# A change to a kernel

A Trainium2 kernel in raw Bass. Each change is traced through the code before it is run; then its result is given, and at the end why.

## The inputs

From the reference program:

~~~python
kernel_name = 'mk_flamingo_gated_d4_seqx_r8_118cc3'
~~~

The reference program's inputs, by name, type and shape:

~~~text
x: float32 [32, 64, 128]
ctx_768: float32 [32, 64, 96]
g_xattn: float32 [4]
g_ffn: float32 [4]
L0_xattn_W_d2v: float32 [128, 96]
L0_xattn_b_d2v: float32 [128]
L0_xattn_W_img: float32 [128, 128]
L0_xattn_b_img: float32 [128]
L0_xattn_W_txt: float32 [128, 128]
L0_xattn_b_txt: float32 [128]
L0_xattn_W_att0: float32 [64, 128]
L0_xattn_b_att0: float32 [64]
L0_xattn_W_att1: float32 [64, 128]
L0_xattn_b_att1: float32 [64]
L0_xattn_W_f1: float32 [512, 256]
L0_xattn_b_f1: float32 [512]
L0_xattn_W_f2: float32 [128, 512]
L0_xattn_b_f2: float32 [128]
L0_ffn_w_gate: float32 [384, 128]
L0_ffn_w_up: float32 [384, 128]
L0_ffn_w_down: float32 [128, 384]
L1_xattn_W_Q: float32 [128, 128]
L1_xattn_W_K: float32 [96, 128]
L1_xattn_W_V: float32 [96, 128]
L1_xattn_W_O: float32 [128, 128]
L1_xattn_ln_lat_g: float32 [128]
L1_xattn_ln_lat_b: float32 [128]
L1_xattn_ln_in_g: float32 [96]
L1_xattn_ln_in_b: float32 [96]
L1_ffn_switch_w: float32 [128, 8]
L1_ffn_switch_b: float32 [8]
L1_ffn_w1: float32 [8, 128, 512]
L1_ffn_b1: float32 [8, 512]
L1_ffn_w2: float32 [8, 512, 128]
L1_ffn_b2: float32 [8, 128]
L2_xattn_Wq: float32 [128, 128]
L2_xattn_bq: float32 [128]
L2_xattn_Wk: float32 [96, 128]
L2_xattn_bk: float32 [128]
L2_xattn_Wv: float32 [96, 128]
L2_xattn_bv: float32 [128]
L2_xattn_Wo: float32 [128, 128]
L2_xattn_bo: float32 [128]
L2_ffn_ln1_g: float32 [128]
L2_ffn_ln1_b: float32 [128]
L2_ffn_attn_w: float32 [128, 128]
L2_ffn_ln2_g: float32 [128]
L2_ffn_ln2_b: float32 [128]
L2_ffn_gate_w: float32 [8, 128]
L2_ffn_gate_proj: float32 [8, 512, 128]
L2_ffn_up_proj: float32 [8, 512, 128]
L2_ffn_down_proj: float32 [8, 128, 512]
L3_xattn_Wq: float32 [128, 1024]
L3_xattn_Wk: float32 [96, 1024]
L3_xattn_Wv: float32 [96, 1024]
L3_xattn_Wo: float32 [1024, 128]
L3_xattn_bo: float32 [128]
L3_ffn_gate_w: float32 [128, 8]
L3_ffn_gate_b: float32 [8]
L3_ffn_w1: float32 [8, 128, 512]
L3_ffn_b1: float32 [8, 512]
L3_ffn_w2: float32 [8, 512, 128]
L3_ffn_b2: float32 [8, 128]
~~~

## The kernel

This version passes the check below. Parts that the changes do not touch are left out, as marked.

~~~python
from contextlib import ExitStack
import numpy as np
import concourse.bass as bass
from concourse import mybir
F32 = mybir.dt.float32
BF16 = mybir.dt.bfloat16
I32 = mybir.dt.int32
U32 = mybir.dt.uint32
ALU = mybir.AluOpType
ACT = mybir.ActivationFunctionType
AX = mybir.AxisListType
RED = bass.bass_isa.ReduceOp
P = 128
B, S, D, C = 32, 64, 128, 96
T = B * S
NT = T // P
NG = B // 4
GT = 4 * S
CH = 512
NC = T // CH
E = 8
F = 512
NF = F // P
I0 = 384
NI = I0 // P
BLK = 32
EPS = 1e-5
TABLE = 14080
ARENA = TABLE + 3 * E * F
MAGIC = 1.5 * 2.0 ** 23
TOPK = {1: 1, 2: 2, 3: 2}
NQ = {l: -(-(TOPK[l] * NT + E - 1) // 4) * 4 for l in TOPK}
QB = {l: sum(NQ[m] for m in TOPK if m < l) for l in TOPK}
HMM = {1: 1, 2: 2, 3: 1}
HB = {l: sum(NQ[m] * HMM[m] for m in TOPK if m < l) for l in TOPK}
KB = {l: sum(TOPK[m] for m in TOPK if m < l) for l in TOPK}
GB = {l: NG * (l - 1) for l in TOPK}
UB = {l: 4 * GB[l] for l in TOPK}
WE = {1: 2 * F + D + NF, 2: 3 * F, 3: 2 * F + D + NF}
UNITS = 4
LAYERS = 4
class Own:
    def __init__(self, eng, sem, default):
        self.eng, self.sem, self.default = eng, sem, default
        self.base, self.n, self.pending = {}, {}, []
    def __call__(self, ins, name=None, by=1):
        name = name or self.default
        ins.then_inc(self.sem(name), by)
        self.add(name, by)
        return ins
    def add(self, name, by):
        self.n[name] = self.n.get(name, 0) + by
        if name not in self.pending:
            self.pending.append(name)
    def wait(self):
        for name in self.pending:
            self.eng.wait_ge(self.sem(name), self.base.get(name, 0) + self.n[name])
        self.pending = []
    def enter(self, i, steps):
        self.outer, self.steps = dict(self.n), steps
        for name, k in steps.items():
            self.base[name] = self.n.get(name, 0) + i * k
            self.n[name] = 0
    def leave(self, turns):
        for name, k in self.steps.items():
            assert self.n[name] == k, (name, self.n[name], k)
            self.n[name] = self.outer.get(name, 0) + turns * k
        self.base, self.pending = {}, list(self.steps)
def flamingo_kernel(nc, a, out, last=8):
    ctx = ExitStack()
    with ctx:
        def sb(name, shape, dt=F32):
            return ctx.enter_context(nc.sbuf_tensor(name, shape, dt))
        sems = {}
        def sem(name):
            if name not in sems:
                sems[name] = ctx.enter_context(nc.semaphore(name))
            return sems[name]
        ps = ctx.enter_context(nc.psum_tensor("ps", [P, 8, CH], F32))
        ident = sb("ident", [P, P])
        identb = sb("identb", [P, P], BF16)
        ones = sb("ones", [1, P])
        headmask = {1: sb("headmask1", [P, 2]), 2: sb("headmask2", [P, 4])}
        gates = sb("gates", [P, 8])
        invcount = sb("invcount", [P, 7])
        before = sb("before", [P, P], BF16)
        onesb = sb("onesb", [P, P], BF16)
        zero = sb("zero", [P, D])
        tile_i = sb("tile_i", [1, max(NQ.values())], I32)
        tile_f = sb("tile_f", [1, max(NQ.values())])
        rank = sb("rank", [P, E])
        x = sb("x", [P, NT, D])
        xh = sb("xh", [P, NT, D])
        xnT = sb("xnT", [P, T])
        ctxT = sb("ctxT", [C, T])
        ctxnT = sb("ctxnT", [C, T])
        bst = sb("bst", [P, NT, 6])
        mv = sb("mv", [P, NT, 2])
        st1 = sb("st1", [P, NT])
        st2 = sb("st2", [P, NT])
        rstd = sb("rstd", [P, NT])
        rstd2 = sb("rstd2", [P, NT])
        arena = sb("arena", [P, ARENA])
        def view(lo, n, p=P):
            return arena[0:p, lo:lo + n]
        W0 = [("d2v", 0, 96), ("img", 96, 128), ("txt", 224, 128), ("att0", 352, 128), ("att1", 480, 128),
              ("f1", 608, 1024), ("f2", 1632, 512)]
        COUNT0 = [P * C, P * P, P * P, P * P, P * P, 512 * 256, 512 * P]
        w0 = sb("w0", [P, 2144])
        q0 = sb("q0", [P, 2144], BF16)
        q0T = sb("q0T", [P, 17, P], BF16)
        wsum = sb("wsum", [P, 7])
        wtot = sb("wtot", [P, 7])
        wscale = sb("wscale", [P, 7])
        whalf = sb("whalf", [P, 7])
        wnhalf = sb("wnhalf", [P, 7])
        bias0 = sb("bias0", [P, 9])
        batt = sb("batt", [P, 2, P])
        bf2 = sb("bf2", [P, P])
        amax = sb("amax", [P, 16])
        amaxp = sb("amaxp", [P, 1])
        amaxg = sb("amaxg", [P, 1])
        iscale = sb("iscale", [P, 1])
        irecip = sb("irecip", [P, 1])
        oscale = sb("oscale", [P, 4])
        wff = sb("wff", [P, 9, P])
        wffs = sb("wffs", [P, 36])
        wffr = sb("wffr", [P, 36])
        wffT = sb("wffT", [P, 9, P])
        WIN = {1: P, 2: P, 3: 1024}
        HEADS = {1: 8, 2: 16, 3: 16}
        wq = {l: sb(f"wq{l}", [P, WIN[l]]) for l in (1, 2, 3)}
        wk = {l: sb(f"wk{l}", [C, WIN[l]]) for l in (1, 2, 3)}
        wv = {l: sb(f"wv{l}", [C, WIN[l]]) for l in (1, 2, 3)}
        wo = {1: sb("wo1", [P, 1, P]), 2: sb("wo2", [P, 1, P]), 3: sb("wo3", [P, 8, P])}
        bqk = sb("bqk", [P, 2])
        rows = sb("rows", [1, 3, P])
        lng = sb("lng", [P, 8])
        gw = {1: sb("gw1", [P, E]), 2: sb("gw2", [P, E]), 3: sb("gw3", [P, E])}
        gwn = sb("gwn", [E, P])
        gb = sb("gb", [1, 2, E])
        attw = sb("attw", [P, P])
        attwT = sb("attwT", [P, P])
        lg = sb("lg", [P, NT, E])
        oh1 = sb("oh1", [P, NT, E])
        oh2 = sb("oh2", [P, NT, E])
        ohb = sb("ohb", [P, NT * E], BF16)
        tmpe = sb("tmpe", [P, NT, E])
        tiles_a = sb("tiles_a", [P, 2 * E])
        tiles_b = sb("tiles_b", [P, 2 * E])
        firstrow = sb("firstrow", [P, E])
        rowf = sb("rowf", [P, NT])
        row = sb("row", [P, 2, NT], U32)
        reached = sb("reached", [1, max(NQ.values()), E])
        expert_f = sb("expert_f", [1, max(NQ.values())])
        expert_of = sb("expert_of", [1, max(NQ.values())], I32)
        v1 = sb("v1", [P, NT])
        v2 = sb("v2", [P, NT])
        v3 = sb("v3", [P, NT])
        sorted_x = nc.dram_tensor("sorted_x", (max(NQ.values()) * P, D), F32, kind="Internal").ap()
        sorted_y = nc.dram_tensor("sorted_y", (max(NQ.values()) * P, D), F32, kind="Internal").ap()
        loads = {}
        N_PAR = {}
        block = ctx.enter_context(nc.Block())
        def table(l):
            return view(TABLE, E * WE[l]).rearrange("p (e n) -> p e n", e=E)
        hT = view(0, 1024).rearrange("p (u f t) -> p u f t", u=2, f=NF)
        sg = view(1024, 1024).rearrange("p (u t) -> p u t", u=2)
        xq = view(2048, 512).rearrange("p (s d) -> p s d", s=4)
        xqT = view(2560, 256).rearrange("p (u t) -> p u t", u=2)
        wst = view(2816, 4 * 3 * F).rearrange("p (s n) -> p s n", s=4)
        yall = view(8960, max(NQ.values()) * D).rearrange("p (q d) -> p q d", d=D)
        ytok = view(8960, 2 * NT * D).rearrange("p (k j d) -> p k j d", k=2, d=D)
        hres = view(0, 2048).rearrange("p (j d) -> p j d", d=D)
        @block.sync
        def _(sp):
            def load(dst, src, s):
                loads[s.name] = loads.get(s.name, 0) + 1
                sp.dma_start(dst, src, allow_slow_non_contiguous=True).then_inc(s, 16)
            xr = a["x"].rearrange("b s d -> (b s) d").rearrange("(j p) d -> p j d", p=P)
            cr = a["ctx_768"].rearrange("b s d -> (b s) d").rearrange("(j p) d -> p j d", p=P)
            load(x[:, :, :], xr, sem("loaded_x"))
            load(view(0, NT * C).rearrange("p (j d) -> p j d", d=C), cr, sem("loaded_ctx"))
            w = sem("loaded_w0")
            load(w0[:, 0:96], a["L0_xattn_W_d2v"], w)
            load(w0[:, 96:224], a["L0_xattn_W_img"], w)
            load(w0[:, 224:352], a["L0_xattn_W_txt"], w)
            for i, nm in enumerate(("L0_xattn_W_att0", "L0_xattn_W_att1")):
                for h in range(2):
                    load(w0[64 * h:64 * h + 64, 352 + 128 * i:480 + 128 * i], a[nm], w)
            load(w0[:, 608:1632].rearrange("p (c n) -> p c n", c=4),
                 a["L0_xattn_W_f1"].rearrange("(c p) n -> p c n", p=P), w)
            load(w0[:, 1632:2144], a["L0_xattn_W_f2"], w)
            def col(v):
                return v.rearrange("(p o) -> p o", o=1)
            for i, nm in enumerate(("b_d2v", "b_img", "b_txt")):
                load(bias0[:, i:i + 1], col(a["L0_xattn_" + nm]), w)
            for i, nm in enumerate(("L0_xattn_b_att0", "L0_xattn_b_att1")):
                for h in range(2):
                    load(bias0[64 * h:64 * h + 64, 3 + i:4 + i], col(a[nm]), w)
                    load(batt[:, i, 64 * h:64 * h + 64], a[nm].rearrange("(o n) -> o n", o=1).partition_broadcast(P), w)
            load(bias0[:, 5:9], a["L0_xattn_b_f1"].rearrange("(f p) -> p f", p=P), w)
            load(bf2[:, :], a["L0_xattn_b_f2"].rearrange("(o n) -> o n", o=1).partition_broadcast(P), w)
            load(gates[:, 0:4], a["g_xattn"].rearrange("(o n) -> o n", o=1).partition_broadcast(P), w)
            load(gates[:, 4:8], a["g_ffn"].rearrange("(o n) -> o n", o=1).partition_broadcast(P), w)
            for i, nm in enumerate(("w_gate", "w_up")):
                load(wff[:, 3 * i:3 * i + 3, :], a["L0_ffn_" + nm].rearrange("(c p) n -> p c n", p=P), sem("loaded_wff"))
            load(wff[:, 6:9, :], a["L0_ffn_w_down"].rearrange("p (c n) -> p c n", c=3), sem("loaded_wff"))
            r = sem("loaded_rest")
# ... lines 210 to 239 left out
            for l in (1, 2, 3):
                if last < 2 * l + 2:
                    continue
                t, par = table(l), sem("loaded_experts")
# ... lines 244 to 263 left out
                def load_tile(i, s_):
                    rows_ = sorted_x[bass.ds((4 * i + s_) * P, P), :] if not isinstance(i, int) else \
                        sorted_x[(4 * i + s_) * P:(4 * i + s_ + 1) * P, :]
                    sp.dma_start(xq[:, s_, :], rows_).then_inc(sem(f"xq_loaded{s_}"), 16)
                def store_tiles(i):
                    sp.wait_ge(sem("y_taken"), QB[l] + 4 * i + 6)
                    if isinstance(i, int):
                        dst, src = sorted_y[4 * i * P:4 * (i + 1) * P, :], yall[:, 4 * i:4 * i + 4, :]
                    else:
                        dst, src = sorted_y[bass.ds(i * 4 * P, 4 * P), :], yall[:, bass.ds(4 * i, 4), :]
                    sp.dma_start(dst.rearrange("(q p) d -> p q d", p=P), src).then_inc(sem("y_stored"), 16)
# ... lines 275 to 315 left out
        NSUB = {1: 2, 2: 4}
# ... lines 317 to 344 left out
        SCALE = {0: 128.0 ** -0.5, 1: 0.25, 2: 8.0 ** -0.5, 3: 0.125}
        CLAMP = 10000.0 / SCALE[2]
        SQRTS = {"one": 1, "two": 2, "both": 2}
        norms = []
        plan = [("one", "ctx"), ("one", "x")]
        if last >= 2: plan += [("one", "x")]
        if last >= 3: plan += [("two", "x")]
        if last >= 4: plan += [("one", "x")]
        if last >= 5: plan += [("one", "x")]
        if last >= 6: plan += [("both", "x"), ("one", "h")]
        if last >= 7: plan += [("one", "x")]
        if last >= 8: plan += [("one", "x")]
        sq_before = [sum(SQRTS[k] for k, _ in plan[:i]) for i in range(len(plan) + 1)]
        @block.gpsimd
        def _(g):
# ... lines 360 to 377 left out
            own.wait()
            own(g.tensor_copy(identb[:, :], ident[:, :]), "constants")
            def sum_rows():
                g.wait_ge(sem("wsum_ready"), 1)
                g.partition_all_reduce(wtot[:, :], wsum[:, :], P, RED.add).then_inc(sem("wtot_ready"), 1)
            sum_rows()
            n_max = 6 + (5 if last >= 2 else 0)
            for k in range(n_max):
                g.wait_ge(sem("amaxp_ready"), k + 1)
                g.partition_all_reduce(amaxg[:, :], amaxp[:, :], P, RED.max).then_inc(sem("amaxg_ready"), 1)
            for l in (1, 2, 3):
                if last < 2 * l + 1:
                    continue
                src = ctxnT if l == 1 else ctxT
# ... lines 392 to 395 left out
                with g.Fori(0, NG) as i:
                    g.wait_ge(sem(f"v_mm_{l}"), 4 * i + 4 if l == 3 else i + 1)
                    g.tensor_copy(ctxs[:, :], src[:, bass.ds(i * GT, GT)]).then_inc(sem("ctx_staged"), 1)
                if last < 2 * l + 2:
                    continue
                if l == 1:
# ... lines 402 to 413 left out
        def _(v):
            own = Own(v, sem, "vec_own")
            k_norm = [0]
            k_max = [0]
            def normalise(src, width, kind, outs, then=None):
# ... lines 419 to 423 left out
                own.wait()
                k = sq_before[k_norm[0]]
                v.tensor_scalar(st1[:, :], mv[:, :, 1], EPS, None, ALU.add).then_inc(sem("var_ready"), 1)
                v.wait_ge(sem("sd_ready"), k + 1)
                own(v.reciprocal(rstd[:, :], st2[:, :]))
                own.wait()
                last_r = rstd
                if kind != "one":
# ... lines 432 to 435 left out
                    v.tensor_scalar(st1[:, :], rstd2[:, :], EPS, None, ALU.add).then_inc(sem("var_ready"), 1)
                    v.wait_ge(sem("sd_ready"), k + 2)
                    own(v.reciprocal(rstd2[:, :], st2[:, :]))
                    own.wait()
# ... lines 440 to 442 left out
                for j in range(NT):
# ... lines 444 to 446 left out
                    v.tensor_scalar(outs[0][:, j, :], src[:, j, :], mv[:, j, 0:1], last_r[:, j:j + 1],
                                    ALU.subtract, ALU.mult).then_inc(sem("norm_ready"), 1)
                k_norm[0] += 1
            def scale_from(parts, floor, levels):
                own.wait()
                v.tensor_reduce(amaxp[:, :], parts, AX.X, ALU.max, apply_absolute_value=True).then_inc(sem("amaxp_ready"), 1)
                k_max[0] += 1
                v.wait_ge(sem("amaxg_ready"), k_max[0])
                if floor == 1e-8:
                    own(v.tensor_scalar(iscale[:, :], amaxg[:, :], floor, 1.0 / levels, ALU.max, ALU.mult))
                else:
                    own(v.tensor_scalar(iscale[:, :], amaxg[:, :], 1.0 / levels, floor, ALU.mult, ALU.max))
                own.wait()
                own(v.reciprocal(irecip[:, :], iscale[:, :]))
                own.wait()
            def quantise(dst, src, scratch):
                own(v.tensor_scalar(scratch, src, irecip[:, 0:1], MAGIC, ALU.mult, ALU.add))
                own.wait()
                own(v.tensor_scalar(dst, scratch, MAGIC, None, ALU.subtract))
            def out_scale(i, w):
                own(v.tensor_tensor(oscale[:, i:i + 1], iscale[:, :], wscale[:, w:w + 1], ALU.mult))
# ... lines 468 to 527 left out
            def chunk_maxima(buf, name, base=0, n=NC):
                for c in range(n):
                    v.wait_ge(sem(name), base + c + 1)
                    own(v.tensor_reduce(amax[:, c:c + 1], buf(c), AX.X, ALU.max, apply_absolute_value=True))
# ... lines 532 to 609 left out
            def add_tiles(name, scalar, banks=(0, 1), base=0):
                for c in range(NC):
                    v.wait_ge(sem(name), c + 1)
                    own(v.scalar_tensor_tensor(x[:, 4 * c:4 * c + 4, :],
                                               ps[:, banks[c % 2], :].rearrange("p (j d) -> p j d", d=D), scalar,
                                               x[:, 4 * c:4 * c + 4, :], ALU.mult, ALU.add), name + "_used")
                own.wait()
            add_tiles("f2_mm", oscale[:, 2:3])
            def finish():
                own.wait()
                v.sem_inc(sem("x_final"), 1)
            if last == 1:
                return finish()
            normalise(x, D, "one", [xh])
# ... lines 624 to 627 left out
            def requantise(buf, name=None):
                own(v.tensor_scalar(buf, buf, irecip[:, 0:1], MAGIC, ALU.mult, ALU.add))
                own.wait()
                own(v.tensor_scalar(buf, buf, MAGIC, iscale[:, 0:1], ALU.subtract, ALU.mult), name)
# ... lines 632 to 667 left out
            add_tiles("down_mm", gates[:, 4:5])
            if last == 2:
                return finish()
            def attention(l):
# ... lines 672 to 692 left out
                def weigh(i, u):
                    n = 2 * sub
                    p_ = t["p"][:, u, 0:w].rearrange("p (n s) -> p n s", s=S)
                    v.wait_ge(sem("s_exp"), UNITS * i + (UB[l] + u + 1))
                    own(v.tensor_reduce(t["sum"][:, u, 0:n], p_, AX.X, ALU.add))
                    own.wait()
                    own(v.reciprocal(t["rec"][:, u, 0:n], t["sum"][:, u, 0:n]))
                    own.wait()
                    v.tensor_tensor(p_, p_, t["rec"][:, u, 0:n].unsqueeze(2).to_broadcast([P, n, S]),
                                    ALU.mult).then_inc(sem("prob"), 1)
# ... lines 703 to 715 left out
                def outputs(i, quartet):
                    v.wait_ge(sem(f"av_mm_{l}"), 2 * i + (quartet + 1))
                    o_ = t["o"].rearrange("p (k h c s) -> p k h c s", k=8, h=2, c=2)
                    for hh in range(2):
                        own(v.tensor_copy(o_[:, 4 * quartet:4 * quartet + 4, hh, 1, :],
                                          ps[:, 5, :].rearrange("p (k h s) -> p k h s", k=4, h=2)[:, :, hh, :]),
                            f"o_half_{l}")
# ... lines 723 to 757 left out
            def one_hot(dst, val, vmax):
                bc = lambda q: q[:, :].unsqueeze(2).to_broadcast([P, NT, E])
                own(v.tensor_reduce(vmax[:, :], val[:, :, :], AX.X, ALU.max))
                own.wait()
                own(v.tensor_tensor(dst[:, :, :], val[:, :, :], bc(vmax), ALU.is_equal))
                own.wait()
                own(v.tensor_tensor(dst[:, :, :], dst[:, :, :], rank[:, :].unsqueeze(1).to_broadcast([P, NT, E]), ALU.mult))
                own.wait()
                own(v.tensor_reduce(v3[:, :], dst[:, :, :], AX.X, ALU.max))
                own.wait()
                own(v.tensor_tensor(dst[:, :, :], dst[:, :, :], bc(v3), ALU.is_equal))
                own.wait()
# ... lines 770 to 834 left out
                def stage(i, s_):
                    e = v.value_load(expert_of[0:1, 4 * i + s_:4 * i + s_ + 1] if isinstance(i, int) else
                                     expert_of[0:1, bass.ds(4 * i + s_, 1)], min_val=0, max_val=E - 1)
                    if not (isinstance(i, int) and 4 * i + s_ < 4):
                        v.wait_ge(sem("y_mm"), 4 * i + (QB[l] + s_ - 3))
                        v.wait_ge(sem("y_taken"), 4 * i + (QB[l] + s_ - 1))
                    v.tensor_copy(wst[:, s_ % 4, 0:WE[l]].unsqueeze(1), table(l)[:, bass.ds(e, 1), :]
                                  ).then_inc(sem("w_staged"), 1)
                def take_output(i, s_):
                    v.wait_ge(sem("y_mm"), 4 * i + (QB[l] + s_ + 1))
                    y = yall[:, 4 * i + s_, :] if isinstance(i, int) else \
                        yall[:, bass.ds(4 * i + s_, 1), :].rearrange("p o d -> p (o d)")
                    src = ps[:, 4 + s_ % 2, 0:P]
                    if l == 2:
                        ins = v.tensor_copy(y, src)
                    else:
                        ins = v.tensor_tensor(y, src, wst[:, s_ % 4, 2 * F:2 * F + D], ALU.add)
                    ins.then_inc(sem("y_taken"), 1)
                def turn(i, first=False, final=False):
                    for s_ in range(4):
                        if not (final and s_ >= 2):
                            stage(i, s_ + 2)
                        if l == 2:
                            v.wait_ge(sem("h_mm"), 8 * i + (HB[l] + 2 * s_ + 2))
                            v.wait_ge(sem("silu_ready"), 4 * i + (s_ + 1))
                            v.tensor_tensor(hT[:, s_ % 2, :, :].rearrange("p f t -> p (f t)"), sg[:, s_ % 2, :], ps[:, 2 + s_ % 2, :], ALU.mult
                                            ).then_inc(sem("gated_ready"), 1)
                        if not (first and s_ == 0):
                            take_output(i, s_ - 1)
# ... lines 864 to 883 left out
            for l in (1, 2, 3):
                normalise(x, D, "two" if l == 1 else "one", [xh])
                v.sem_inc(sem("att_open"), 1)
                attention(l)
                if last == 2 * l + 1:
                    return finish()
                if l != 2:
# ... lines 891 to 901 left out
                experts(l)
                if last == 2 * l + 2:
                    return finish()
        @block.scalar
        def _(s):
            own = Own(s, sem, "act_own")
            k_norm = [0]
            m_tr = [0]
            def deviations(kind="one"):
                for _ in range(SQRTS[kind]):
                    k_norm[0] += 1
                    s.wait_ge(sem("var_ready"), k_norm[0])
                    s.activation(st2[:, :], st1[:, :], ACT.Sqrt).then_inc(sem("sd_ready"), 1)
            def to_feature(dst, w=P, g=None, b=None):
                m = m_tr[0]
                for c in range(NC):
                    s.wait_ge(sem("norm_T"), NC * m + c + 1)
                    o, i_ = dst[0:w, CH * c:CH * c + CH], ps[0:w, c % 2, :]
                    if g is None:
                        ins = s.copy(o, i_)
                    else:
                        ins = s.activation(o, i_, ACT.Identity, bias=b, scale=g)
                    ins.then_inc(sem("norm_feature"), 1)
                m_tr[0] += 1
            s.wait_ge(sem("loaded_w0"), 16 * N_W0)
            s.activation(gates[:, :], gates[:, :], ACT.Tanh).then_inc(sem("gates_ready"), 1)
            for n in range(3):
# ... lines 929 to 931 left out
                if n == 0:
                    own(s.copy(q0T[0:C, 0, :], src[0:C, 0, :]))
                    s.copy(q0T[:, 1:8, :], src[:, 1:8, :]).then_inc(sem("q0T_ready"), 1)
                else:
                    s.copy(q0T[:, 8 * n:8 * n + k, :], src[:, 0:k, :]).then_inc(sem("q0T_ready"), 1)
            for n in range(3):
                k = min(4, 9 - 4 * n)
# ... lines 939 to 947 left out
            def linear(base, name, dst, sc, bi, banks=4):
                for c in range(NC):
                    s.wait_ge(sem("lin0"), base + c + 1)
                    s.activation(dst[:, CH * c:CH * c + CH], ps[:, 4 + c, :], ACT.Identity, bias=bias0[:, bi:bi + 1],
                                 scale=oscale[:, sc:sc + 1]).then_inc(sem(name), 1)
# ... lines 953 to 981 left out
            for n in range(NF * NC):
                f, c = n // NC, n % NC
                s.wait_ge(sem("f1_mm"), n + 1)
                s.activation(h0[:, f, CH * c:CH * c + CH], ps[:, n % 4, :], ACT.Relu, bias=bias0[:, 5 + f:6 + f],
                             scale=oscale[:, 1:2]).then_inc(sem("h0_ready"), 1)
            if last == 1:
                return
            deviations()
            to_feature(xnT)
            for w, buf in ((0, gate0), (1, up0)):
                for n in range(NI * NC):
# ... lines 993 to 995 left out
                    if w == 1 and c == NC - 1:
                        s.wait_ge(sem("gu_quant"), f + 1)
                        s.activation(sig0[:, f, :], gate0[:, f, :], ACT.Sigmoid).then_inc(sem("sig_ready"), 1)
            if last == 2:
                return
            def attention(l):
# ... lines 1002 to 1004 left out
                def expo(i, u):
                    s.wait_ge(sem(f"s_sub_{l}"), UNITS * i + (u + 3))
                    p_ = t["p"][:, u, 0:w]
                    s.activation(p_, p_, ACT.Exp, scale=SCALE[l]).then_inc(sem("s_exp"), 1)
                def probT(i, u):
                    s.wait_ge(sem("pT_mm"), UNITS * i + (UB[l] + u + 1))
                    s.copy(t["pt"][:, u % 2, 0:sub, :], ps[:, 2 + u % 2, 0:sub * P].rearrange("p (h n) -> p h n", n=P)
                           ).then_inc(sem("pT_ready"), 1)
# ... lines 1013 to 1039 left out
                def outputs(i, quartet):
                    s.wait_ge(sem(f"av_mm_{l}"), 2 * i + (quartet + 1))
                    o_ = t["o"].rearrange("p (k h c s) -> p k h c s", k=8, h=2, c=2)
                    for hh in range(2):
                        s.copy(o_[:, 4 * quartet:4 * quartet + 4, hh, 0, :],
                               ps[:, 4, :].rearrange("p (k h s) -> p k h s", k=4, h=2)[:, :, hh, :]
                               ).then_inc(sem(f"o_other_{l}"), 1)
                def narrow(i, u):
                    if l == 3:
                        return
                    s.wait_ge(sem(f"av_mm_{l}"), UNITS * i + (u + 1))
                    for c in range(2):
                        ins = s.copy(t["o"][32 * u:32 * u + 32, 0:GT].rearrange("p (h c s) -> p h c s", h=2, c=2)[:, :, c, :],
                                     ps[32 * c:32 * c + 32, 4 + u % 2, 0:P].rearrange("p (h s) -> p h s", h=2))
                    ins.then_inc(sem(f"o_other_{l}"), 1)
# ... lines 1055 to 1098 left out
                def operand(i, s_):
                    s.wait_ge(sem("xq_T"), 4 * i + (QB[l] + s_ + 1))
                    o, src = xqT[:, s_ % 2, :], ps[:, 6 + s_ % 2, 0:P]
                    if l == 2:
                        ins = s.activation(o, src, ACT.Identity, bias=lng[:, 7:8], scale=lng[:, 6:7])
                    else:
                        ins = s.copy(o, src)
                    ins.then_inc(sem("xqT_ready"), 1)
                def hidden(i, s_):
                    if l == 2:
                        s.wait_ge(sem("h_mm"), 8 * i + (HB[l] + 2 * s_ + 1))
                        s.activation(sg[:, s_ % 2, :], ps[:, s_ % 2, :], ACT.Silu).then_inc(sem("silu_ready"), 1)
                        return
                    b1 = wst[:, s_ % 4, 2 * F + D:2 * F + D + NF]
                    s.wait_ge(sem("h_mm"), 4 * i + (HB[l] + s_ + 1))
                    for f in range(NF):
                        s.activation(hT[:, s_ % 2, f, :], ps[:, s_ % 2, P * f:P * f + P], fn, bias=b1[:, f:f + 1]
                                     ).then_inc(sem("hidden_ready"), 1)
                operand(0, 0)
                turns = NQ[l] // 4
                def turn(i, final=False):
                    for s_ in range(4):
                        if not (final and s_ == 3):
                            operand(i, s_ + 1)
                        hidden(i, s_)
# ... lines 1124 to 1126 left out
            for l in (1, 2, 3):
# ... lines 1128 to 1132 left out
                attention(l)
                if last == 2 * l + 1:
                    return
                if l == 2:
# ... lines 1137 to 1147 left out
                experts(l)
                if last == 2 * l + 2:
                    return
        @block.tensor
        def _(t_):
            pe = t_
            m_tr = [0]
            k_norm = [0]
            def tiles_T(src, w, wait, feature):
                m = m_tr[0]
                for c in range(NC):
                    if c >= 2:
                        pe.wait_ge(sem("norm_feature"), feature + c - 1)
                    for k in range(4):
                        j = 4 * c + k
                        if wait:
                            pe.wait_ge(sem("norm_ready"), NT * k_norm[0] + j + 1)
                        ins = pe.transpose(ps[0:w, c % 2, P * k:P * k + P], src[:, j, :], ident[:, :])
                    ins.then_inc(sem("norm_T"), 1)
                m_tr[0] += 1
                if wait:
                    k_norm[0] += 1
            pe.wait_ge(sem("constants"), 1)
            pe.wait_ge(sem("q0_ready"), 1)
            for n in range(17):
                src = q0[:, 0:96] if n == 0 else q0[:, 96 + 128 * (n - 1):96 + 128 * n]
                o = ps[0:src.shape[1], n // 8, :].bitcast(BF16)[:, P * (n % 8):P * (n % 8) + P]
                ins = pe.transpose(o, src, identb[:, :])
                if n % 8 == 7 or n == 16:
                    ins.then_inc(sem("q0_T"), 1)
            pe.wait_ge(sem("wff_ready"), 1)
            for n in range(9):
                ins = pe.transpose(ps[:, 3 + n // 4, P * (n % 4):P * (n % 4) + P], wff[:, n, :], ident[:, :])
                if n % 4 == 3 or n == 8:
                    ins.then_inc(sem("wff_T"), 1)
            pe.wait_ge(sem("loaded_ctx"), 16)
            pe.wait_ge(sem("q0T_ready"), 3)
            tiles_T(ctok, C, False, 0)
            def bf_tiles_T(src, w, name):
                for j in range(NT):
                    o = ps[0:w, 2 + j // 8, :].bitcast(BF16)[:, P * (j % 8):P * (j % 8) + P]
                    ins = pe.transpose(o, src[:, j, :], identb[:, :])
                    if j % 8 == 7:
                        ins.then_inc(sem(name), 1)
            pe.wait_ge(sem("qctx_ready"), 1)
            bf_tiles_T(qctx, C, "qctx_T")
            pe.wait_ge(sem("qctxT_ready"), 2)
            pe.wait_ge(sem("wffT_ready"), 3)
            for c in range(NC):
                pe.matmul(ps[:, 4 + c, :], q0T[0:C, 0, :], qT[0:C, CH * c:CH * c + CH], start=True, stop=True
                          ).then_inc(sem("lin0"), 1)
            pe.wait_ge(sem("norm_feature"), NC)
            for c in range(NC):
                if c >= 2:
                    pe.wait_ge(sem("norm_feature"), NC + 2 * (c - 1))
                for k in range(4):
                    j = 4 * c + k
                    pe.wait_ge(sem("norm_ready"), j + 1)
                    ins = pe.transpose(ps[0:C, c % 2, P * k:P * k + P], xh[:, j, 0:C], ident[:, :])
                ins.then_inc(sem("norm_T"), 1)
            m_tr[0] = 2
            k_norm[0] = 2
            pe.wait_ge(sem("qtok_ready"), 1)
            bf_tiles_T(qtok, D, "qtok_T")
            pe.wait_ge(sem("qtokT_ready"), 2)
            pe.wait_ge(sem("act0_ready"), NC)
            for c in range(NC):
                pe.matmul(ps[:, 4 + c, :], q0T[:, 2, :], qT[:, CH * c:CH * c + CH], start=True, stop=True
                          ).then_inc(sem("lin0"), 1)
            pe.wait_ge(sem("fused0_ready"), NC)
            pe.wait_ge(sem("qT_ready"), 1)
            for c in range(NC):
                pe.matmul(ps[:, 4 + c, :], q0T[:, 1, :], qT[:, CH * c:CH * c + CH], start=True, stop=True
                          ).then_inc(sem("lin0"), 1)
            pe.wait_ge(sem("act0_ready"), 3 * NC)
            pe.wait_ge(sem("qT_ready"), 2)
            for r in range(2):
                for c in range(NC):
                    if r:
                        pe.wait_ge(sem("kT_ready"), c + 1)
                    pe.matmul(ps[:, c, :], q0T[:, 3 + r, :], qT[:, CH * c:CH * c + CH], start=True, stop=True
                              ).then_inc(sem("lin0"), 1)
                for c in range(NC):
                    if r:
                        pe.wait_ge(sem("ktok_ready"), c + 1)
                    for k in range(4):
                        j = 4 * c + k
                        ins = pe.matmul(ps[:, 4 + c, P * k:P * k + P], qT[:, P * j:P * j + P], q0T[:, 3 + r, :],
                                        start=True, stop=True)
                    ins.then_inc(sem("ktok_mm"), 1)
            pe.wait_ge(sem("kT_ready"), 2 * NC)
            pe.wait_ge(sem("ktok_ready"), 2 * NC)
            for r in range(2):
                if r:
                    pe.wait_ge(sem("fused_ready"), 4)
                for g in range(NG):
                    for c in range(2):
                        for hh in range(2):
                            b = 4 * g + 2 * hh + c
                            n = 2 * (g % 4) + c
                            ins = pe.matmul(ps[64 * hh:64 * hh + 64, g // 4, S * n:S * n + S],
                                            fused[:, S * b:S * b + S], kT[r][:, S * b:S * b + S], start=True, stop=True)
                    if g % 4 == 3:
                        ins.then_inc(sem("s0_mm"), 1)
                for u in range(2):
                    pe.wait_ge(sem("s0_prob"), 2 * r + u + 1)
                    for g in range(4):
                        ins = pe.transpose(ps[:, 2 + u, P * g:P * g + P], prob[:, 512 * u + P * g:512 * u + P * g + P],
                                           ident[:, :])
                    ins.then_inc(sem("pT0_mm"), 1)
                for u in range(2):
                    pe.wait_ge(sem("probT0_ready"), 2 * r + u + 1)
                    for c in range(2):
                        for g in range(4):
                            for hh in range(2):
                                j = 2 * (4 * u + g) + hh
                                n = 2 * g + hh
                                ins = pe.matmul(ps[:, 4 + 2 * u + c, S * n:S * n + S],
                                                ktok[r][64 * c:64 * c + 64, j, :],
                                                probT[64 * c:64 * c + 64, 4 * u + g, 64 * hh:64 * hh + 64],
                                                start=True, stop=True)
                        ins.then_inc(sem("av0_mm"), 1)
            pe.wait_ge(sem("qT_ready"), 3)
            for n in range(NF * NC):
                f, c = n // NC, n % NC
                if n >= 4:
                    pe.wait_ge(sem("h0_ready"), n - 3)
                pe.matmul(ps[:, n % 4, :], q0T[:, 5 + 2 * f, :], qT[:, CH * c:CH * c + CH], start=True, stop=False)
                pe.matmul(ps[:, n % 4, :], q0T[:, 6 + 2 * f, :],
                          qavg[:, 8 * c:8 * c + 8].unsqueeze(2).to_broadcast([P, 8, S]),
                          start=False, stop=True).then_inc(sem("f1_mm"), 1)
            def token_products(name, n, lhsT, rhs):
                for c in range(NC):
                    if c >= 2:
                        pe.wait_ge(sem(name + "_used"), c - 1)
                    for k in range(4):
                        j = 4 * c + k
                        for f in range(n):
                            ins = pe.matmul(ps[:, c % 2, P * k:P * k + P], lhsT(f, j), rhs(f), start=(f == 0),
                                            stop=(f == n - 1))
                    ins.then_inc(sem(name), 1)
            pe.wait_ge(sem("qh_ready"), NF)
            pe.wait_ge(sem("h0_ready"), NF * NC)
            token_products("f2_mm", NF, lambda f, j: qh[:, f, P * j:P * j + P], lambda f: q0T[:, 13 + f, :])
            if last == 1:
                return
            pe.wait_ge(sem("xq_ready"), 1)
            feature = [3 * NC]
            def norm_T():
                tiles_T(xh, D, True, feature[0])
                feature[0] += NC
                pe.wait_ge(sem("norm_feature"), feature[0])
            norm_T()
            for w in range(2):
                for n in range(NI * NC):
                    f, c = n // NC, n % NC
                    if n + w >= 4 or w:
                        pe.wait_ge(sem("gu_ready"), NI * NC * w + n - 3)
                    pe.matmul(ps[:, n % 4, :], wffT[:, 3 * w + f, :], xnT[:, CH * c:CH * c + CH], start=True, stop=True
                              ).then_inc(sem("gu_mm"), 1)
            pe.wait_ge(sem("o_ready"), 1)
            token_products("down_mm", NI, lambda f, j: gate0[:, f, P * j:P * j + P], lambda f: wffT[:, 6 + f, :])
            if last == 2:
                return
            def attention(l):
                t = att(l)
                d = WIN[l] // HEADS[l]
                sub = 4 if l != 1 else 2
                nkk = {1: 2, 2: 4, 3: 4}[l]
                def apart():
                    pe.sem_inc(sem("waited"), 1)
                def at_group(src, i):
                    return src[:, i * GT:i * GT + GT] if isinstance(i, int) else src[:, bass.ds(i * GT, GT)]
                def queries_keys(i):
                    xg = at_group(xnT, i)
                    cg = at_group(ctxnT if l == 1 else ctxT, i)
                    if l != 3:
                        if not (isinstance(i, int) and i == 0):
                            pe.wait_ge(sem(f"x_added_{l}"), i)
                        pe.matmul(ps[:, 6, 0:GT], wq[l][:, :], xg, start=True, stop=True).then_inc(sem(f"q_mm_{l}"), 1)
                        pe.matmul(ps[:, 7, 0:GT], wk[l][:, :], cg, start=True, stop=True).then_inc(sem(f"k_mm_{l}"), 1)
                        return
                    for j in range(4):
                        if j >= 2:
                            pe.wait_ge(sem(f"q_ready_{l}"), 4 * i + (j - 1))
                        for k in range(2):
                            n = 2 * j + k
                            ins = pe.matmul(ps[:, 6 + j % 2, GT * k:GT * k + GT], wq[l][:, P * n:P * n + P], xg,
                                            start=True, stop=True)
                        ins.then_inc(sem(f"q_mm_{l}"), 1)
                    for j in range(4):
                        if j < 2:
                            pe.wait_ge(sem(f"q_ready_{l}"), 4 * i + (j + 3))
                        else:
                            pe.wait_ge(sem(f"k_ready_{l}"), 4 * i + (j - 1))
                        for k in range(2):
                            n = 2 * j + k
                            ins = pe.matmul(ps[:, 6 + j % 2, GT * k:GT * k + GT], wk[l][:, P * n:P * n + P], cg,
                                            start=True, stop=True)
                        ins.then_inc(sem(f"k_mm_{l}"), 1)
                def value_rows(i):
                    pe.wait_ge(sem("ctx_staged"), i + (GB[l] + 1))
                    if l != 3:
                        for hh in range(2):
                            o = ps[:, 7, P * hh:P * hh + P]
                            ins = pe.matmul(o, ctxs[:, P * hh:P * hh + P], wv[l][:, :], start=True, stop=(l == 1))
                            if l == 2:
                                ins = pe.matmul(o, ones[:, :], rows[:, 0, :], start=False, stop=True)
                        ins.then_inc(sem(f"v_mm_{l}"), 1)
                        return
                    for j in range(4):
                        if j == 1:
                            pe.wait_ge(sem(f"x_added_{l}"), i + 1)
                        elif j > 1:
                            pe.wait_ge(sem(f"v_ready_{l}"), 4 * i + (j - 1))
                        hh, half = j // 2, j % 2
                        pe.matmul(ps[:, 7 - j % 2, :], ctxs[:, P * hh:P * hh + P], wv[l][:, 512 * half:512 * half + 512],
                                  start=True, stop=True).then_inc(sem(f"v_mm_{l}"), 1)
                def scores(i, u):
                    pe.wait_ge(sem(f"s_sub_{l}"), UNITS * i + (u + 1))
                    if u == 0:
                        pe.wait_ge(sem(f"q_ready_{l}"), (4 if l == 3 else 1) * (i + 1))
                        pe.wait_ge(sem(f"k_ready_{l}"), nkk * (i + 1))
                    apart()
                    for c in range(2):
                        for hh in range(2):
                            lo = S * (2 * hh + c)
                            if l != 3:
                                r = 32 * u
                                o = ps[64 * hh:64 * hh + 64, u % 2, 0:2 * sub * S]
                                ins = pe.matmul(o.rearrange("p (h c s) -> p h c s", c=2, s=S)[:, :, c, :], t["q"][r:r + 32, 0, lo:lo + S],
                                                t["k"][r:r + 32, :, lo:lo + S], start=True, stop=True)
                            else:
                                r = 64 * (u % 2)
                                for k in range(4):
                                    ch = 4 * (u // 2) + k
                                    ins = pe.matmul(ps[64 * hh:64 * hh + 64, u % 2, S * (2 * k + c):S * (2 * k + c) + S],
                                                    t["q"][r:r + 64, ch, lo:lo + S], t["k"][r:r + 64, ch, lo:lo + S],
                                                    start=True, stop=True)
                    ins.then_inc(sem("s_mm"), 1)
                def turn(i, u):
                    pe.wait_ge(sem("prob"), UNITS * i + (UB[l] + u + 1))
                    for k in range(sub):
                        ins = pe.transpose(ps[:, 2 + u % 2, P * k:P * k + P], t["p"][:, u, P * k:P * k + P], ident[:, :])
                    ins.then_inc(sem("pT_mm"), 1)
                def values(i, u):
                    pe.wait_ge(sem("pT_ready"), UNITS * i + (UB[l] + u + 1))
                    if l != 3:
                        pe.wait_ge(sem(f"o_other_{l}"), UNITS * i + (u + 1))
                        for hh in range(2):
                            for k in range(sub):
                                ins = pe.matmul(ps[0:64, 4 + u % 2, S * hh:S * hh + S],
                                                t["v"][:, 4 * hh + u, 64 * k:64 * k + 64],
                                                t["pt"][:, u % 2, k, S * hh:S * hh + S], start=(k == 0), stop=(k == sub - 1))
                        ins.then_inc(sem(f"av_mm_{l}"), 1)
                        return
                    apart()
                    for c in range(2):
                        r = 64 * c
                        for hh in range(2):
                            for k in range(sub):
                                pt = t["pt"][r:r + 64, u % 2, k, 64 * hh:64 * hh + 64]
                                h = 2 * (4 * (u // 2) + k) + u % 2
                                q = 64 * (u % 2)
                                o = ps[q:q + 64, 4 + c, P * k + S * hh:P * k + S * hh + S]
                                ins = pe.matmul(o, t["v"][r:r + 64, hh, d * h:d * h + d], pt, start=True, stop=True)
                    if u % 2:
                        ins.then_inc(sem(f"av_mm_{l}"), 1)
                def project_out(i):
                    if l != 3:
                        pe.wait_ge(sem(f"o_other_{l}"), UNITS * i + 6)
                    else:
                        pe.wait_ge(sem(f"o_half_{l}"), 4 * i + 4)
                        pe.wait_ge(sem(f"o_other_{l}"), 4 * i + 4)
                    for hh in range(2):
                        o = ps[:, 6, P * hh:P * hh + P]
                        n = WIN[l] // P
                        for k in range(n):
                            lt = t["o"][:, P * hh:P * hh + P] if l != 3 else \
                                t["o"].rearrange("p (k n) -> p k n", k=8)[:, k, P * hh:P * hh + P]
                            ins = pe.matmul(o, lt, wo[l][:, k, :], start=(k == 0), stop=(l == 1 and k == n - 1))
                        if l > 1:
                            ins = pe.matmul(o, ones[:, :], rows[:, l - 1, :], start=False, stop=True)
                    ins.then_inc(sem("att_mm"), 1)
                def group(i, more):
                    value_rows(i)
                    scores(i, 2)
                    turn(i, 1)
                    pe.wait_ge(sem(f"v_ready_{l}"), 4 * i + 4 if l == 3 else i + 1)
                    values(i, 0)
                    scores(i, 3)
                    turn(i, 2)
                    values(i, 1)
                    if more:
                        queries_keys(i + 1)
                        scores(i + 1, 0)
                    turn(i, 3)
                    if l == 3:
                        pe.wait_ge(sem(f"o_half_{l}"), 4 * i + 2)
                        pe.wait_ge(sem(f"o_other_{l}"), 4 * i + 2)
                    values(i, 2)
                    if more:
                        scores(i + 1, 1)
                    values(i, 3)
                    if more:
                        turn(i + 1, 0)
                    project_out(i)
                pe.nop().then_inc(sem(f"v_mm_{l}"), 4 if l == 3 else 1)
                queries_keys(0)
                scores(0, 0)
                scores(0, 1)
                turn(0, 0)
                with pe.Fori(0, NG - 1) as i:
                    group(i, True)
                group(NG - 1, False)
            def experts(l):
                for j in range(NT):
                    o = ps[:, 7, E * j:E * j + E]
                    ins = pe.matmul(o, xnT[:, P * j:P * j + P], gw[l][:, :], start=True, stop=(l == 2))
                    if l != 2:
                        ins = pe.matmul(o, ones[:, :], gb[:, l // 2, :], start=False, stop=True)
                ins.then_inc(sem("logits"), 1)
                pe.wait_ge(sem("choice_ready"), l)
                w = NT * E
                pe.matmul(ps[:, 6, 0:w], before[:, :], ohb[:, :], start=True, stop=False)
                for j in range(1, NT):
                    pe.matmul(ps[:, 6, E * j:w], onesb[:, :], ohb[:, 0:w - E * j], start=False, stop=(j == NT - 1))
                for j in range(NT):
                    ins = pe.matmul(ps[:, 5, 0:E], onesb[:, :], ohb[:, E * j:E * j + E], start=(j == 0), stop=(j == NT - 1))
                ins.then_inc(sem("places_mm"), 1)
                if l == 2:
                    t = table(l)
                    pe.wait_ge(sem("loaded_experts"), 16 * N_PAR[l])
                    for n in range(3 * E):
                        if n >= 4:
                            pe.wait_ge(sem("wexpT_ready"), n - 3)
                        for f in range(NF):
                            lo = F * (n % 3) + P * f
                            ins = pe.transpose(ps[:, n % 4, P * f:P * f + P], t[:, n // 3, lo:lo + P], ident[:, :])
                        ins.then_inc(sem("wexp_T"), 1)
                    pe.wait_ge(sem("wexpT_ready"), 3 * E)
                def load_T(i, s_):
                    pe.wait_ge(sem(f"xq_loaded{s_ % 4}"), 16 * (i + (QB[l] // 4 + s_ // 4 + 1)))
                    pe.transpose(ps[:, 6 + s_ % 2, 0:P], xq[:, s_ % 4, :], ident[:, :]).then_inc(sem("xq_T"), 1)
                def hidden(i, s_):
                    pe.wait_ge(sem("xqT_ready"), 4 * i + (QB[l] + s_ + 1))
                    pe.wait_ge(sem("w_staged"), 4 * i + (QB[l] + s_ + 1))
                    for m in range(2 if l == 2 else 1):
                        for f in range(NF):
                            lo = F * m + P * f
                            ins = pe.matmul(ps[:, 2 * m + s_ % 2, P * f:P * f + P], wst[:, s_ % 4, lo:lo + P],
                                            xqT[:, s_ % 2, :], start=True, stop=True)
                        ins.then_inc(sem("h_mm"), 1)
                def output(i, s_):
                    pe.wait_ge(sem("y_taken"), 4 * i + (QB[l] + s_ + 1))
                    if l == 2:
                        pe.wait_ge(sem("gated_ready"), 4 * i + (s_ + 1))
                    else:
                        pe.wait_ge(sem("hidden_ready"), 16 * i + (4 * s_ + 4 + (0 if l == 1 else 4 * NQ[1])))
                    lo = 2 * F if l == 2 else F
                    for f in range(NF):
                        ins = pe.matmul(ps[:, 4 + s_ % 2, 0:P], hT[:, s_ % 2, f, :], wst[:, s_ % 4, lo + P * f:lo + P * f + P],
                                        start=(f == 0), stop=(f == NF - 1))
                    ins.then_inc(sem("y_mm"), 1)
                def turn(i, first=False, final=False):
                    for s_ in range(4):
                        if not (final and s_ == 3):
                            load_T(i, s_ + 1)
                        hidden(i, s_)
                        if not (first and s_ == 0):
                            output(i, s_ - 1)
                load_T(0, 0)
                turn(0, first=True)
                turns = NQ[l] // 4
                with pe.Fori(1, turns - 1) as i:
                    turn(i)
                turn(turns - 1, final=True)
                output(turns - 1, 3)
            for l in (1, 2, 3):
                norm_T()
                attention(l)
                if last == 2 * l + 1:
                    return
                norm_T()
                if l == 2:
                    pe.transpose(ps[:, 7, 0:P], attw[:, :], ident[:, :])
                    pe.transpose(ps[:, 7, P:P + E], gwn[:, :], ident[0:E, 0:E]).then_inc(sem("prep2_T"), 1)
                    pe.wait_ge(sem("prep2_ready"), 1)
                    for c in range(NC):
                        if c >= 2:
                            pe.wait_ge(sem("hres_ready"), c - 1)
                        for k in range(4):
                            j = 4 * c + k
                            ins = pe.matmul(ps[:, 4 + c % 2, P * k:P * k + P], xnT[:, P * j:P * j + P], attwT[:, :],
                                            start=True, stop=True)
                        ins.then_inc(sem("attw_mm"), 1)
                    norm_T()
                experts(l)
                if last == 2 * l + 2:
                    return
_OUTS = [((B, S, D), "float32")]
def kernel(**inputs):
    import numpy as _np
    import concourse.bacc as _bacc
    from concourse import mybir as _mybir
    from concourse.bass_utils import run_bass_kernel_spmd as _run
    nc = _bacc.Bacc("TRN2", target_bir_lowering=False, num_devices=1)
    arrays, args = {}, {}
    for name, value in inputs.items():
        arr = _np.ascontiguousarray(value)
        arrays[f"in_{name}"] = arr
        args[name] = nc.dram_tensor(f"in_{name}", arr.shape, _mybir.dt.from_np(arr.dtype), kind="ExternalInput").ap()
    shape, dtype = _OUTS[0]
    out = nc.dram_tensor("out_0", shape, _mybir.dt.from_np(_np.dtype(dtype)), kind="ExternalOutput").ap()
    flamingo_kernel(nc, args, out)
    r = _run(nc, [arrays], core_ids=[0])
    return r.results[0]["out_0"]
~~~

## The check

Each version is built for the chip and then run in the instruction-level simulator with its race detector on. The run must end, and the outputs must be finite and agree with the reference within bounds. A version can fail by a data race, a semaphore race, a deadlock, NaN or inf, wrong values, a read of memory that it has not written, or a refusal by the build. The simulator fills memory that was never written with NaN and refuses most reads of bytes that still belong to an earlier tile.

## Change 1, to the kernel above

~~~diff
--- before.py
+++ after.py
@@ -66,7 +66,7 @@
             assert self.n[name] == k, (name, self.n[name], k)
             self.n[name] = self.outer.get(name, 0) + turns * k
         self.base, self.pending = {}, list(self.steps)
-def flamingo_kernel(nc, a, out, last=8):
+def flamingo_kernel(nc, a, out, last=2 * LAYERS):
     ctx = ExitStack()
     with ctx:
         def sb(name, shape, dt=F32):
@@ -1293,6 +1293,10 @@
                 return
             pe.wait_ge(sem("xq_ready"), 1)
             feature = [3 * NC]
+            def warm(n):
+                pe.wait_ge(sem("sd_ready"), sq_before[k_norm[0]] + 1)
+                for _ in range(n):
+                    pe.matmul(ps[:, 3, :], identb[:, :], q0T[:, 0:4, :].rearrange("p a b -> p (a b)"), start=True, stop=True)
             def norm_T():
                 tiles_T(xh, D, True, feature[0])
                 feature[0] += NC
@@ -1524,6 +1528,7 @@
                 turn(turns - 1, final=True)
                 output(turns - 1, 3)
             for l in (1, 2, 3):
+                warm(20)
                 norm_T()
                 attention(l)
                 if last == 2 * l + 1:
~~~

### Trace

1. The hunks, in order.
- Hunk 1: default `last=8` becomes `last=2 * LAYERS`. With `LAYERS = 4` the value is 8.
- Hunk 2: a new PE helper `warm(n)` waits on `sd_ready`, then issues n matmuls into PSUM bank 3, stationary `identb[:, :]`, moving `q0T[:, 0:4, :]`.
- Hunk 3: `warm(20)` is called at the head of each l = 1, 2, 3, before `norm_T()`.

2. Hunk 1: does the depth change? 2 * 4 = 8, and `kernel` calls `flamingo_kernel(nc, args, out)` without `last`. It is the same program, so this closes.

3. Can the new wait hang? `tiles_T` raises PE's `k_norm` once per waited norm.
- Before l = 1: it is set to 2, then the layer-0 norm makes 3. `plan[0:3]` holds three "one", so `sq_before[3]` = 3 and the wait is `sd_ready >= 4`. Vector's `normalise(..., "two")` waits for `k + 1` = 4 on its first root.
- Before l = 2: two norms later `k_norm` = 5, `sq_before[5]` = 3 + 2 + 1 = 6, and the wait is 7.
- Before l = 3: l = 2 calls `norm_T` three times, so `k_norm` = 8. `sq_before[8]` = 6 + 1 + 2 + 1 = 10, and the wait is 11.
Each value is one that Scalar's `deviations` must reach before Vector can continue. None of these roots depends on the PE's warm matmuls. The increments come from ScalarE alone, so the wait is also unambiguous.

4. Is bank 3 still in use when warm writes it?
- l = 1: the last use was gate/up, n = 11 of the second pass. PE then waits `o_ready` and issues `down_mm` into banks 0 and 1. The `sd_ready` 4 root follows the Vector `add_tiles("down_mm", ...)` and normalisation. The gate/up evacuation lines are left out, so their exact chain is not traced further.
- l = 2: attention(1) used bank 3 for u = 1, 3. The reader is Scalar's `probT`, and `values` waits `pT_ready` for the last unit. Experts(1) uses only banks 0 and 1 for hidden.
- l = 3: experts(2) used bank 3 for the up product. Vector reads it and increments `gated_ready`, and PE's `output(turns - 1, 3)` waits for that count.
No printed line leaves a reader of bank 3 open.

5. Does the result in bank 3 disturb a later one? The next uses are PE transposes in `turn`, or `start=True` matmuls and transposes in experts. The Trainium skill's PSUM page says a `first_mm` clears the bank's bits and overwrites, and that matmul writes land in issue order. A stale value in bank 3 therefore has no printed consumer.

6. Operand legality: `identb` is bf16 [128, 128] and `q0T` is bf16. Slots 0 to 3 of 128 give 512 contiguous moving columns, and the output is 512 fp32 = 2048 bytes, one bank. This is legal by shape.

7. Who wrote every byte of `q0T[:, 0:4, :]`? The rhs spans partitions 0 to 127 of slots 0, 1, 2 and 3. The writers are:
- slot 0: `own(s.copy(q0T[0:C, 0, :], src[0:C, 0, :]))` with C = 96, so partitions 0 to 95 only;
- slots 1 to 7: `s.copy(q0T[:, 1:8, :], src[:, 1:8, :])`, all partitions.
That leaves partitions 96 to 127 of slot 0, 32 × 128 bf16 elements, outside every printed write. The source agrees: for n = 0 the PE transposes `q0[:, 0:96]` to `ps[0:src.shape[1], ...]`, giving 96 output rows. The other printed reader is narrow too: `q0T[0:C, 0, :]` in the `lin0` matmul. Does a fill exist elsewhere? The Pool setup and a few Scalar lines are left out. No printed line clears `q0T`, and the split copy exists exactly because slot 0 has 96 rows.

8. What the read does: the contraction runs over all 128 partitions, so rows 96 to 127 of slot 0 enter the sum. Those bytes hold the simulator's NaN, and 0 × NaN is NaN, so all 128 rows of columns 0 to 127 in bank 3 would become NaN. Step 5 shows the NaN would not reach `out`. The read itself remains: the first warm matmul before l = 1 takes in SBUF bytes the kernel never wrote.

9. Ordering of the written part: PE waits `q0T_ready` 3 before the first layer-0 tiles, so slots 1 to 3 and rows 0 to 95 are settled. `q0T` is its own tensor, not part of `arena`, so later layers do not overwrite it.

10. Weighing: waits, counts, banks and shapes close on the printed lines. The fault that remains is certain on every schedule, namely the first matmul of `warm(20)` at l = 1 reading `q0T[96:128, 0, :]`. The forecast is a refusal for a read of never-written memory. The less likely alternative is that the NaN is reported in PSUM instead.

Verdict before the run: it reads memory that it has not written, or goes out of bounds (chance of passing: 8 in 100).

### Result

The version read memory that it had not written, or went out of bounds.

~~~text
RuntimeError: Attempt to read data for sbuf tensor q0T (id: 33) accessed memory that's partially uninitialized
~~~

## Trying a fix

Step 7 already found this: the message's `q0T` is partially uninitialized at `q0T[96:128, 0, :]`, which `warm` reads. A repair that keeps the 512-column output must supply 512 written moving columns. Slots 1 to 4 do, all coming from the full-partition copy of slots 1 to 7, and need no fill.

~~~diff
--- before.py
+++ after.py
@@ -1297,5 +1297,5 @@
                 pe.wait_ge(sem("sd_ready"), sq_before[k_norm[0]] + 1)
                 for _ in range(n):
-                    pe.matmul(ps[:, 3, :], identb[:, :], q0T[:, 0:4, :].rearrange("p a b -> p (a b)"), start=True, stop=True)
+                    pe.matmul(ps[:, 3, :], identb[:, :], q0T[:, 1:5, :].rearrange("p a b -> p (a b)"), start=True, stop=True)
             def norm_T():
                 tiles_T(xh, D, True, feature[0])
~~~

Slots 1 to 4 are written on all 128 partitions before PE passes `q0T_ready` 3, and the operand keeps its 512 contiguous columns, so the refused read disappears. No count, wait or allocation moves. What remains is a fault hidden so far: a reader of bank 3 in a left-out line, above all the gate/up evacuation, or an objection to the new `sd_ready` wait. The chain through Vector's norm makes both unlikely. Chance of passing: 91 in 100.

The patched version passed the check.

The run confirms that slots 1 to 4 are readable whole at every `warm(20)`, and that no fault hidden behind the first one fails the check; it was not run on a chip. The patch cures the fault and gives up nothing: the waits, the 20 matmuls, bank 3 and the 512 columns stay. Filling rows 96 to 127 of slot 0 would also do, at the price of another write. The left-out evacuation of bank 3 was weighed as a risk, and the run raised nothing there.

## Why change 1 failed

The rule that decides the case, that a plain matmul's read must not touch never-written bytes, comes from the check and the message. Before the change the `lin0` matmul kept to it with `q0T[0:C, 0, :]`, the same 96 partitions that Scalar's copy fills.

On a chip (not run) the harm is likely none. The product goes to bank 3, no printed line reads it, and later writers are start=True matmuls or transposes. The PSUM page says a `first_mm` overwrites. Only the checker objects.

The trace in hindsight. The forecast was right. Step 7 decided it by setting the 96 written partitions of slot 0 against the 128 read; step 8 followed the read. The recount agrees: waits of 4, 7 and 11 from `sq_before` 3, 6 and 10, and 32 × 128 unwritten elements. Step 4 left the gate/up evacuation of bank 3 unread, and step 7 left open a fill in unprinted Pool or Scalar lines. The message settles the second: no fill covered all of those bytes before the read. The simulator pass of the patched version, with the same waits and bank, shows that the bank 3 writes and the `sd_ready` waits raise nothing there.

To carry over. When an added instruction reads an existing buffer, compare its partition and slot range with each writer's range, since a slot filled on only 96 of 128 partitions is not readable whole by a plain matmul.
